# A change to a kernel

A Trainium2 kernel in raw Bass. Each change is traced through the code before it is run; then its result is given, and at the end why.

## The inputs

From the reference program:

~~~python
kernel_name = 'mk_gnn_preln_d1_gnn_r8_bfe1f3'
_drawn_inputs = setup_inputs
def setup_inputs(seed: int=0):
    np.random.seed(seed)
    _w = jnp.asarray
    def _rec_inputs():
        import jax
        import jax.numpy as jnp
        _gk = jax.random.key(seed)
        x = -0.000202 + 1 * jax.random.normal(jax.random.fold_in(_gk, 1), (6250, 128), jnp.float32)
        src = jax.random.randint(jax.random.fold_in(_gk, 2), (100000,), 0, 6250, jnp.int32)
        dst = jax.random.randint(jax.random.fold_in(_gk, 3), (100000,), 0, 6250, jnp.int32)
        _o = jnp.argsort(dst, stable=True)
        src = src[_o]
        dst = dst[_o]
        edge_attr_64 = 0.000189758 + 1.00013 * jax.random.normal(jax.random.fold_in(_gk, 11), (100000, 64), jnp.float32)
        return (x, src, dst, edge_attr_64)
    x, src, dst, edge_attr_64 = _rec_inputs()
    def _L0_gnn_setup():
        import jax, jax.numpy as jnp
        import numpy as np
        NODE_DIM, EDGE_DIM, OUT_DIM = (128, 64, 128)
        N_NODES, N_EDGES = (6250, 100000)
        key = jax.random.key(seed)
        ks = jax.random.split(key, 12)
        x = jax.random.normal(ks[0], (N_NODES, NODE_DIM), dtype=jnp.float32)
        edge_index = jax.random.randint(ks[1], (2, N_EDGES), 0, N_NODES, dtype=jnp.int64)
        edge_attr = jax.random.normal(ks[2], (N_EDGES, EDGE_DIM), dtype=jnp.float32)
        s = 0.05
        W1 = jax.random.normal(ks[3], (NODE_DIM + EDGE_DIM, OUT_DIM), dtype=jnp.float32) * s
        b1 = jnp.zeros((OUT_DIM,), dtype=jnp.float32)
        W2 = jax.random.normal(ks[4], (OUT_DIM, OUT_DIM), dtype=jnp.float32) * s
        b2 = jnp.zeros((OUT_DIM,), dtype=jnp.float32)
        Wm = jax.random.normal(ks[5], (OUT_DIM, OUT_DIM), dtype=jnp.float32) * s
        bm = jnp.zeros((OUT_DIM,), dtype=jnp.float32)
        Wx = jax.random.normal(ks[6], (OUT_DIM, OUT_DIM), dtype=jnp.float32) * s
        bx = jnp.zeros((OUT_DIM,), dtype=jnp.float32)
        Ws = jax.random.normal(ks[7], (OUT_DIM, OUT_DIM), dtype=jnp.float32) * s
        bs = jnp.zeros((OUT_DIM,), dtype=jnp.float32)
        return {'x': x, 'edge_index': edge_index, 'edge_attr': edge_attr, 'W1': W1, 'b1': b1, 'W2': W2, 'b2': b2, 'Wm': Wm, 'bm': bm, 'Wx': Wx, 'bx': bx, 'Ws': Ws, 'bs': bs}
    _L0_gnn_all = _L0_gnn_setup()
    _L0_gnn_in = {k: v for k, v in _L0_gnn_all.items() if k in ('W1', 'b1', 'W2', 'b2', 'Wm', 'bm', 'Wx', 'bx', 'Ws', 'bs')}
    del _L0_gnn_all
    return {'x': x, 'src': src, 'dst': dst, 'edge_attr_64': edge_attr_64, 'L0_gnn_W1': _L0_gnn_in['W1'], 'L0_gnn_b1': _L0_gnn_in['b1'], 'L0_gnn_W2': _L0_gnn_in['W2'], 'L0_gnn_b2': _L0_gnn_in['b2'], 'L0_gnn_Wm': _L0_gnn_in['Wm'], 'L0_gnn_bm': _L0_gnn_in['bm'], 'L0_gnn_Wx': _L0_gnn_in['Wx'], 'L0_gnn_bx': _L0_gnn_in['bx'], 'L0_gnn_Ws': _L0_gnn_in['Ws'], 'L0_gnn_bs': _L0_gnn_in['bs']}
def setup_inputs(seed=0):
    import zlib
    import numpy as np
    out = dict(_drawn_inputs(seed))
    spreads = {'L0_gnn_b1': (0.0, 0.1),
     'L0_gnn_b2': (0.0, 0.1),
     'L0_gnn_bm': (0.0, 0.1),
     'L0_gnn_bx': (0.0, 0.1),
     'L0_gnn_bs': (0.0, 0.1)}
    factors = {}
    for name, (base, spread) in spreads.items():
        noise = np.random.default_rng([zlib.crc32(name.encode()), seed]).standard_normal(out[name].shape)
        drawn = base * np.exp(spread * noise) if base else spread * noise
        out[name] = jnp.asarray(drawn.astype(out[name].dtype))
    for name, factor in factors.items():
        out[name] = (out[name] * factor).astype(out[name].dtype)
    return out
~~~

## The kernel

This version passes the check below. Parts that the changes do not touch are left out, as marked.

~~~python
from contextlib import ExitStack
import concourse.bass as bass
from concourse import mybir
F32 = mybir.dt.float32
BF16 = mybir.dt.bfloat16
I32 = mybir.dt.int32
ALU = mybir.AluOpType
ACT = mybir.ActivationFunctionType
AX = mybir.AxisListType
P = 128
BIG = 1e30
EPS = 1e-5
def at_least(engine, semaphore, value, alone=False):
    if isinstance(value, int) and value <= 0:
        return
    engine.wait_ge(semaphore, value)
    if alone:
        engine.nop(nofuse=True)
U = 4
def rolled(engine, n, order):
    least, most = min(o for _, o in order), max(o for _, o in order)
    first = -(least // U) * U + U
    last = n - most
    last -= (last - first) % U
    def at(t):
        for step, o in order:
            if 0 <= t + o < n:
                step((t + o) // U, (t + o) % U)
    for t in range(-most, first):
        at(t)
    with engine.Fori(first // U, last // U) as i:
        for k in range(U):
            for step, o in order:
                step(i + (k + o) // U, (k + o) % U)
    for t in range(last, n - least):
        at(t)
def gnn_kernel(nc, x, dst, edge, W1, b1, W2, b2, Wm, bm, Wx, bx, Ws, bs, out):
    N, F = x.shape
    E, FE = edge.shape
    assert F == P and 2 * FE == P
    L = 4
    NPP = -(-N // P)
    FULL = N // NPP
    REST = N - FULL * NPP
    EVEN = FULL // 16 * 16
    CHUNKS = E // L
    T = -(-(CHUNKS + NPP * P) // P)
    PREP = T // U
    BS = 250
    NB = E // BS
    assert FULL == P - 1 and E % BS == 0 and E % L == 0 and T <= 256 and NPP <= PREP
    utab = nc.dram_tensor("utab", (NPP * P, F), F32, kind="Internal").ap()
    rtab = nc.dram_tensor("rtab", (T * P, 2 * F), F32, kind="Internal").ap()
    chunk_rows = edge.rearrange("(c l) f -> c (l f)", l=L)
    search_rows = dst.rearrange("(a b) -> a b", b=BS)
    def node_rows(a):
        whole = a[0:FULL * NPP, :].rearrange("(p b) f -> p b f", b=NPP)
        return ((0, EVEN, NPP, whole[0:EVEN]), (EVEN, FULL, NPP, whole[EVEN:FULL]),
                (FULL, FULL + 1, REST, a[FULL * NPP:N, :].rearrange("(p b) f -> p b f", b=REST)))
    with ExitStack() as ctx:
        def sb(name, shape, dt=F32):
            return ctx.enter_context(nc.sbuf_tensor(name, shape, dt))
        def sem(name):
            return ctx.enter_context(nc.semaphore(name))
        bank = [ctx.enter_context(nc.psum_tensor(f"bank{i}", [P, 512], F32)) for i in range(8)]
# ... lines 66 to 74 left out
        iotab = sb("iotab", [P, 256], BF16)
# ... lines 76 to 85 left out
        xs = sb("xs", [P, PREP, F])
# ... lines 87 to 101 left out
        some = sb("some", [P, PREP])
        edge_i = sb("edge_i", [P, 2, NPP], I32)
        edge_f = sb("edge_f", [P, 2, NPP])
        chunk_i = sb("chunk_i", [P, 2, NPP], I32)
        chunk_f = sb("chunk_f", [P, 2, NPP])
        place_i = sb("place_i", [P, 2, NPP], I32)
        place_f = sb("place_f", [P, 2, NPP])
        slot_f = sb("slot_f", [P, 2, NPP])
        slot_i = sb("slot_i", [P, 2, NPP], I32)
        tile_i = sb("tile_i", [P, 2, NPP], I32)
        tile_f = sb("tile_f", [P, 2, NPP])
        lane_i = sb("lane_i", [P, 2, NPP], I32)
        lane_f = sb("lane_f", [P, 2, NPP])
        mark = sb("mark", [P, 2, NPP])
        slots_l = sb("slots_l", [P, NPP])
        others = sb("others", [P, NPP])
        slotf = sb("slotf", [P, T])
        sloti = sb("sloti", [P, T], I32)
        starts = sb("starts", [P, T], BF16)
        goes_on = sb("goes_on", [P, T], BF16)
        before = sb("before", [P, T])
        after = sb("after", [P, T])
        total = sb("total", [P, T])
# ... lines 125 to 131 left out
        base = sb("base", [1, T])
        base_i = sb("base_i", [1, T], I32)
        s_rel = sb("s_rel", [P, T], BF16)
        row = sb("row", [P, 1])
        row_i = sb("row_i", [P, 1], I32)
        stage = ctx.enter_context(ExitStack())
        def ring(name, shape, dt=F32):
            return stage.enter_context(nc.sbuf_tensor(name, shape, dt))
        last_i = ring("last_i", [1, NB], I32)
        last_f = ring("last_f", [1, NB])
        lasts = ring("lasts", [P, NB])
        found = ring("found", [P, NPP + 1, BS], I32)
        half_less_node = ring("half_less_node", [P, NPP + 1])
        signs = ring("signs", [P, NPP + 1])
        junk = ring("junk", [P, U, NB])
        junk2 = ring("junk2", [P, U, NB])
        lane_hot = ring("lane_hot", [P, U, 2, P], BF16)
        tile_hot = ring("tile_hot", [P, U, 2, T], BF16)
        hn = ring("hn", [P, U, F])
        hT = ring("hT", [P, U, F])
        x_in = sem("x_in")
        w_in = sem("w_in")
        last_in = sem("last_in")
        zeroed = sem("zeroed")
        const_done = sem("const_done")
        pool_chain = sem("pool_chain")
        dve_chain = sem("dve_chain")
        lasts_ready = sem("lasts_ready")
        lasts_bc = sem("lasts_bc")
        lasts_done = sem("lasts_done")
# ... lines 162 to 171 left out
        wT_done = sem("wT_done")
        w2o_done = sem("w2o_done")
        w1u_done = sem("w1u_done")
        h_done = sem("h_done")
        h_turned = sem("h_turned")
        hT_done = sem("hT_done")
        uv_done = sem("uv_done")
        u_read = sem("u_read")
        v_read = sem("v_read")
        hot_done = sem("hot_done")
        hot_used = sem("hot_used")
        starts_done = sem("starts_done")
        prefix_done = sem("prefix_done")
        base_done = sem("base_done")
        base_bc = sem("base_bc")
        utab_out = sem("utab_out")
        chain = [0]
        def link(dve, instruction):
            chain[0] += 1
            instruction.then_inc(dve_chain, 1)
            dve.wait_ge(dve_chain, chain[0])
        HALF = (NPP + 1) // 2
        X_DMAS, W_DMAS = 3, 13
        with nc.Block() as block:
            @block.sync
            def _(sp):
                sp.dma_start(last_i[:, :], search_rows[:, BS - 1:BS].rearrange("a b -> b a"),
                             allow_slow_non_contiguous=True).then_inc(last_in, 16)
                sp.wait_ge(zeroed, 1)
                for p0, p1, nb, rows in node_rows(x):
                    sp.dma_start(xs[p0:p1, 0:nb, :], rows).then_inc(x_in, 16)
                sp.dma_start(w1u[:, 0, :], W1[0:F, :]).then_inc(w_in, 16)
                sp.dma_start(w2[:, :], W2).then_inc(w_in, 16)
                for o, a in enumerate((Ws, Wm, Wx)):
                    sp.dma_start(wo[:, o, :], a).then_inc(w_in, 16)
                for o, a in enumerate((b1, b2)):
                    sp.dma_start(b12[:, o:o + 1], a.rearrange("(f a) -> f a", a=1)).then_inc(w_in, 16)
                for t, a in ((b1r[:, :], b1), (bor[:, 0, :], bm), (bor[:, 1, :], bx), (bor[:, 2, :], bs)):
                    sp.dma_start(t, a.rearrange("(a f) -> a f", a=1).broadcast_to([P, F])).then_inc(w_in, 16)
                sp.dma_start(w1b[0:FE, 0, :], W1[F:F + FE, :]).then_inc(w_in, 16)
                sp.dma_start(w1b[FE:P, 1, :], W1[F:F + FE, :]).then_inc(w_in, 16)
                sp.wait_ge(u_read, NPP)
                sp.dma_start(utab.rearrange("(p b) f -> p b f", b=NPP), us[:, :, :]).then_inc(utab_out, 16)
                sp.wait_ge(utab_out, 16)
            @block.scalar
            def _(act):
                act.wait_ge(lasts_done, 1)
                def add_signs(i, k):
                    j = U * i + k
                    b = bass.ds(j + HALF, 1)
                    at_least(act, signs_step, j - 1)
                    nc.scalar.activation(junk2[:, k, :], lasts[:, :], ACT.Sign, bias=half_less_node[:, b],
                                         accum_out=signs[:, b]).then_inc(signs_step, 1)
                rolled(act, NPP + 1 - HALF, [(add_signs, 0)])
                act.wait_ge(w_step, 1)
                nc.scalar.activation(w_turned[:, :, :], ps_r[:, 0:2 * P], ACT.Copy).then_inc(wT_done, 1)
                act.wait_ge(w_step, 2)
                nc.scalar.activation(w2o[:, :, :], ps_z[1][:, 0:3 * F], ACT.Copy).then_inc(w2o_done, 1)
                act.wait_ge(w_step, 3)
                nc.scalar.activation(w1u[:, 1, :], ps_r[:, 0:F], ACT.Copy)
                nc.scalar.activation(bv[:, :, :], ps_r[:, F:3 * F], ACT.Copy).then_inc(w1u_done, 1)
                act.wait_ge(var_done, 1)
                nc.scalar.activation(sd[:, 0, :], sd[:, 1, :], ACT.Sqrt).then_inc(sd_done, 1)
                act.wait_ge(rstd_done, 1)
                def normalise(i, k):
                    b = U * i + k
                    at_least(act, h_turned, b - U + 1)
                    nc.scalar.activation(hn[:, k, :], xs[:, bass.ds(b, 1), :], ACT.Relu, scale=rstd[:, bass.ds(b, 1)],
                                         bias=shift[:, bass.ds(b, 1)]).then_inc(h_done, 1)
                def take_h(i, k):
                    b = U * i + k
                    at_least(act, h_turned, b + 1)
                    at_least(act, uv_done, b - U + 1)
                    nc.scalar.activation(hT[:, k, :], ps_t[k % 2][:, 0:F], ACT.Copy).then_inc(hT_done, 1)
                def take_v(i, k):
                    b = U * i + k
                    at_least(act, u_read, b + 1)
                    nc.scalar.activation(vs[:, bass.ds(b, 1), :], ps_m[k % 2][:, F:2 * F], ACT.Copy).then_inc(v_read, 1)
                rolled(act, NPP, [(take_h, 0), (normalise, 2), (take_v, -2)])
            @block.gpsimd
            def _(pool):
                nc.gpsimd.iota(nodei[:, :], pattern=[[1, NPP + 1]], base=0, channel_multiplier=NPP)
                nc.gpsimd.memset(ones[:, :], 1.0).then_inc(const_done, 1)
                nc.gpsimd.memset(xs[:, REST:PREP, :], 0.0)
                nc.gpsimd.memset(w1b[:, :, :], 0.0).then_inc(zeroed, 1)
                nc.gpsimd.iota(iota_i[:, :], pattern=[[1, 256]], base=0, channel_multiplier=0)
                nc.gpsimd.iota(sloti[:, :], pattern=[[P, T]], base=0, channel_multiplier=1)
                nc.gpsimd.memset(ident[:, :], 0.0)
                nc.gpsimd.memset(identb[:, :], 0.0)
                nc.gpsimd.memset(neg_ident[:, :], 0.0)
                nc.gpsimd.memset(onesb[:, :], 1.0)
                nc.gpsimd.iota(row_i[:, :], pattern=[[1, 1]], base=0, channel_multiplier=1)
                nc.gpsimd.memset(zeros[:, :], 0.0)
                nc.gpsimd.memset(vs[:, NPP:PREP, :], 0.0)
                nc.gpsimd.memset(count[:, NPP:PREP], 0.0)
                nc.gpsimd.memset(some[:, NPP:PREP], 0.0)
                nc.gpsimd.memset(tri[:, :], 1.0).then_inc(pool_chain, 1)
                pool.wait_ge(pool_chain, 1)
                for m, v in ((ident, 1.0), (identb, 1.0), (neg_ident, -BIG)):
                    nc.gpsimd.affine_select(out=m[:, :], in_=m[:, :], compare_op=ALU.not_equal, fill=v, base=0,
                                            pattern=[[-1, P]], channel_multiplier=1)
                nc.gpsimd.affine_select(out=tri[:, :], in_=tri[:, :], compare_op=ALU.is_ge, fill=0.0, base=0,
                                        pattern=[[1, P]], channel_multiplier=-1).then_inc(const_done, 1)
                pool.wait_ge(coarse_done, 1)
                def find_block(i, k):
                    b = U * i + k
                    if not (isinstance(i, int) and i == 0):
                        pool.wait_ge(found_in[k], 16 * i)
                    pool.indirect_dma_start(
                        out=found[:, b, :], out_offset=None, in_=search_rows,
                        in_offset=bass.IndirectOffsetOnAxis(ap=coarse_i[:, b:b + 1], axis=0)
                    ).then_inc(found_in[k], 16)
                for b in range(NPP + 1):
                    find_block(b // U, b % U)
            @block.tensor
            def _(pe):
                pe.wait_ge(const_done, 1)
                pe.wait_ge(lasts_ready, 1)
                nc.tensor.matmul(ps_z[0][:, 0:NB], ones[0:1, :], last_f[0:1, :], start=True,
                                 stop=True).then_inc(lasts_bc, 1)
                pe.wait_ge(const_done, 2)
                pe.wait_ge(w_in, 16 * W_DMAS)
                nc.tensor.transpose(ps_r[:, 0:P], w2[:, :], ident[:, :])
                nc.tensor.transpose(ps_r[:, P:2 * P], w1u[:, 0, :], ident[:, :]).then_inc(w_step, 1)
                pe.wait_ge(wT_done, 1)
                nc.tensor.matmul(ps_z[1][:, 0:3 * F], w_turned[:, 0, :], wo[:, :, :], start=True,
                                 stop=True).then_inc(w_step, 1)
                pe.wait_ge(w2o_done, 1)
                b1_rows, b2_rows = (b12[:, o:o + 1].broadcast_to([P, P]) for o in range(2))
                nc.tensor.matmul(ps_r[:, 0:F], w_turned[:, 1, :], w2o[:, 2, :], start=True, stop=True)
                nc.tensor.matmul(ps_r[:, F:2 * F], b1_rows, w2o[:, 2, :], start=True, stop=False)
                nc.tensor.matmul(ps_r[:, F:2 * F], b2_rows, wo[:, 2, :], start=False, stop=False)
                nc.tensor.matmul(ps_r[:, F:2 * F], b2_rows, wo[:, 1, :], start=False, stop=True)
                nc.tensor.matmul(ps_r[:, 2 * F:3 * F], b2_rows, wo[:, 0, :], start=True,
                                 stop=True).then_inc(w_step, 1)
                pe.wait_ge(w1u_done, 1)
                def turn_h(i, k):
                    b = U * i + k
                    at_least(pe, h_done, b + 1)
                    at_least(pe, hT_done, b - 1)
                    nc.tensor.transpose(ps_t[k % 2][:, 0:F], hn[:, k, :], ident[:, :]).then_inc(h_turned, 1)
                def uv_product(i, k):
                    b = U * i + k
                    at_least(pe, hT_done, b + 1)
                    at_least(pe, v_read, b - 1)
                    nc.tensor.matmul(ps_m[k % 2][:, 0:2 * F], hT[:, k, :], w1u[:, :, :], start=True, stop=False,
                                     skip_group_check=True)
                    nc.tensor.matmul(ps_m[k % 2][:, F:2 * F], ones[0:1, :], bv[0:1, 0, :], start=False, stop=True,
                                     skip_group_check=True).then_inc(uv_done, 1)
                rolled(pe, NPP, [(turn_h, 1), (uv_product, 0)])
                def add_nodes(i, k):
                    b = U * i + k
                    at_least(pe, hot_done, b + 1)
                    is_int = isinstance(b, int)
                    for j, marks in enumerate((ps_mask, ps_z[0])):
                        last = nc.tensor.matmul(marks[:, 0:T], lane_hot[:, k, j, :], tile_hot[:, k, j, :],
                                                start=is_int and b == 0, stop=is_int and b == NPP - 1)
                    last.then_inc(hot_used, 1)
                rolled(pe, NPP, [(add_nodes, 0)])
                pe.wait_ge(starts_done, 1)
                nc.tensor.matmul(ps_r[:, 0:T], tri[:, :], starts[:, :], start=True, stop=True)
                nc.tensor.matmul(ps_r[:, 256:256 + T], onesb[:, :], starts[:, :], start=True,
                                 stop=True).then_inc(prefix_done, 1)
                pe.wait_ge(base_done, 1)
                nc.tensor.matmul(ps_z[1][:, 0:T], ones[0:1, :], base[0:1, :], start=True, stop=True).then_inc(base_bc, 1)
            @block.vector
            def _(dve):
# ... lines 339 to 347 left out
                def count_blocks(i, k):
                    b = U * i + k
                    at_least(dve, coarse_step, b - 1)
                    v.tensor_scalar(junk[:, k, :], lasts[:, :], nodef[:, bass.ds(b, 1)], 0.0, ALU.is_lt, ALU.add,
                                    accum_out=coarse[:, bass.ds(b, 1)]).then_inc(coarse_step, 1)
                rolled(dve, HALF, [(count_blocks, 0)])
                dve.wait_ge(signs_step, NPP + 1 - HALF)
# ... lines 355 to 360 left out
                def row_stats(i, k):
                    b = bass.ds(U * i + k, 1)
                    v.bn_stats(stats[:, b, :], xs[:, b, :]).then_inc(stats_done, 1)
                rolled(dve, NPP, [(row_stats, 0)])
                dve.wait_ge(stats_done, NPP)
                for b in range(NPP):
                    last = v.bn_aggr(mv[:, b, :], stats[:, b, :])
                link(dve, last)
                v.tensor_scalar(sd[:, 1, :], mv[:, :, 1], EPS, None, ALU.add).then_inc(var_done, 1)
                dve.wait_ge(sd_done, 1)
                link(dve, v.reciprocal(sd[:, 2, :], sd[:, 0, :]))
# ... lines 372 to 375 left out
                link(dve, v.tensor_tensor(shift[:, :], mv[:, :, 0], rstd[:, :], ALU.mult))
                v.tensor_scalar(shift[:, :], shift[:, :], -1.0, None, ALU.mult).then_inc(rstd_done, 1)
                v.tensor_copy(row[:, :], row_i[:, :])
                dve.wait_ge(const_done, 2)
# ... lines 380 to 384 left out
                def add_b1(i, k):
                    at_least(dve, uv_done, U * i + k + 1)
                    v.tensor_tensor(us[:, bass.ds(U * i + k, 1), :], ps_m[k % 2][:, 0:F], b1r[:, :],
                                    ALU.add).then_inc(u_read, 1)
                def count_edges(i, k):
                    b = U * i + k
                    dve.wait_ge(found_in[k], 16 * i + 16)
                    at_least(dve, fine_step, b - 1)
                    v.tensor_scalar(junk[:, k, 0:BS], found[:, bass.ds(b, 1), :], nodef[:, bass.ds(b, 1)], 0.0,
                                    ALU.is_lt, ALU.add, accum_out=fine[:, bass.ds(b, 1)]).then_inc(fine_step, 1)
                rolled(dve, NPP, [(count_edges, 0), (add_b1, 0)])
                count_edges(NPP // U, NPP % U)
# ... lines 397 to 409 left out
                v.tensor_scalar(some[:, 0:NPP], count[:, 0:NPP], 0.0, None, ALU.is_gt)
                link(dve, v.tensor_copy(chunk_f[:, :, :], chunk_i[:, :, :]))
                for j in range(2):
                    last = v.tensor_tensor(slot_f[:, j, :], chunk_f[:, j, :], nodef[:, 0:NPP], ALU.add)
                link(dve, last)
                v.tensor_scalar(mark[:, 0, :], place_f[:, 0, :], 1.0, None, ALU.add)
                link(dve, v.tensor_copy(slot_i[:, :, :], slot_f[:, :, :]))
                v.tensor_scalar(tile_i[:, :, :], slot_i[:, :, :], 7, None, ALU.logical_shift_right)
                v.tensor_scalar(lane_i[:, :, :], slot_i[:, :, :], P - 1, None, ALU.bitwise_and)
                link(dve, v.tensor_tensor(mark[:, 1, :], place_f[:, 1, :], some[:, 0:NPP], ALU.add))
                v.tensor_scalar(mark[:, 1, :], mark[:, 1, :], -1.0, float(L), ALU.mult, ALU.add)
                v.tensor_copy(tile_f[:, :, :], tile_i[:, :, :])
                link(dve, v.tensor_copy(lane_f[:, :, :], lane_i[:, :, :]))
                def one_hots(i, k):
                    b = bass.ds(U * i + k, 1)
                    at_least(dve, hot_used, U * i + k - U + 1)
                    for j in range(2):
                        v.tensor_scalar(lane_hot[:, k, j, :], iotab[:, 0:P], lane_f[:, j, b], None, ALU.is_equal)
                        last = v.tensor_scalar(tile_hot[:, k, j, :], iotab[:, 0:T], tile_f[:, j, b], mark[:, j, b],
                                               ALU.is_equal, ALU.mult)
                    last.then_inc(hot_done, 1)
                rolled(dve, NPP, [(one_hots, 0)])
                v.reciprocal(rcount[:, :], rcount[:, :])
                link(dve, v.tensor_tensor(slots_l[:, :], slot_f[:, 1, :], slot_f[:, 0, :], ALU.subtract))
                link(dve, v.tensor_scalar(slots_l[:, :], slots_l[:, :], 1.0, float(L), ALU.add, ALU.mult))
                v.tensor_tensor(others[:, :], slots_l[:, :], count[:, 0:NPP], ALU.subtract)
                dve.wait_ge(hot_used, NPP)
                v.tensor_scalar(starts[:, :], ps_mask[:, 0:T], 0.0, None, ALU.is_gt).then_inc(starts_done, 1)
                v.tensor_scalar(before[:, :], ps_mask[:, 0:T], -1.0, 0.0, ALU.add, ALU.max)
                v.tensor_copy(after[:, :], ps_z[0][:, 0:T])
                dve.wait_ge(starts_done, 1)
                v.tensor_scalar(goes_on[:, :], starts[:, :], -1.0, 1.0, ALU.mult, ALU.add)
                dve.wait_ge(prefix_done, 1)
                link(dve, v.tensor_copy(total[:, :], ps_r[:, 256:256 + T]))
# ... lines 444 to 446 left out
                link(dve, v.tensor_tensor(s_node[:, :], upto[:, :], ps_r[:, 0:T], ALU.add))
                v.tensor_scalar(base[0:1, :], s_node[0:1, :], float(NPP * P - P), None, ALU.min).then_inc(base_done, 1)
                link(dve, v.tensor_tensor(upto[:, :], slotf[:, :], s_node[:, :], ALU.subtract))
                v.tensor_scalar(s_index[:, :], upto[:, :], float(CHUNKS - 1), None, ALU.min)
# ... lines 451 to 495 left out
        AHEAD = 3
        def upto_last(t):
            return min(t, T) if isinstance(t, int) else t
        with nc.Block() as block:
            @block.gpsimd
            def _(pool):
                def take_index(i, k):
                    t = U * i + k
                    if not (isinstance(i, int) and i == 0):
                        pool.wait_ge(ea_in[k], 16 * i)
                    nc.gpsimd.tensor_copy(idx[:, k, :], s_index[:, bass.ds(t, 1)]).then_inc(idx_done, 1)
                def gather(i, k):
                    t = U * i + k
                    at_least(pool, idx_done, t + 1)
                    at_least(pool, turned, t - U + 1, alone=True)
                    pool.indirect_dma_start(
                        out=ea[:, k, :], out_offset=None, in_=chunk_rows,
                        in_offset=bass.IndirectOffsetOnAxis(ap=idx[:, k, :], axis=0)
                    ).then_inc(ea_in[k], 16)
                def sum_edges(i, k):
                    t = U * i + k
                    at_least(pool, rp_done, t + 1)
                    nc.gpsimd.tensor_tensor(half[:, k, :, :], rp[:, k, 0:2, :], rp[:, k, 2:4, :],
                                            ALU.add).then_inc(half_done, 1)
                    at_least(pool, half_done, t + 1)
                    at_least(pool, scan_done, t - U + 1)
                    nc.gpsimd.tensor_tensor(rsum[:, k, :], half[:, k, 0, :], half[:, k, 1, :],
                                            ALU.add).then_inc(rsum_done, 1)
                rolled(pool, T, [(take_index, 4), (sum_edges, 0), (gather, 4)])
            @block.tensor
            def _(pe):
                def spread(i, k):
                    t = U * i + k
                    at_least(pe, scan_done, t - 5)
                    at_least(pe, sel_done, t)
                    nc.tensor.matmul(ps_mask[:, 2 * P:3 * P], s_rel[:, bass.ds(t, 1)].broadcast_to([P, P]),
                                     identb[:, :], start=True, stop=True).then_inc(spread_done, 1)
                def turn(i, k):
                    t = U * i + k
                    at_least(pe, ea_done, t + 1)
                    pe.wait_ge(uw_in[k], 16 * i + 16)
                    at_least(pe, sel_done, t + 1)
                    at_least(pe, eaT_done, t - 1)
                    nc.tensor.transpose(ps_t[k % 2][:, 0:P], ea[:, k, 0:P], ident[:, :])
                    nc.tensor.transpose(ps_t[k % 2][:, P:2 * P], ea[:, k, P:2 * P], ident[:, :])
                    nc.tensor.matmul(ps_t[k % 2][:, 2 * P:3 * P], uw[:, k, :], sel[:, k, :], start=True,
                                     stop=True).then_inc(turned, 1)
                def edge_product(i, k):
                    t = U * i + k
                    at_least(pe, eaT_done, t + 1)
                    at_least(pe, rp_done, t - 1)
                    z = ps_z[k % 2].rearrange("f (j r s) -> f j r s", j=L // 2, r=2)
                    for r in range(2):
                        last = nc.tensor.matmul(z[:, :, r, :], w1b[:, r, :], eaT[:, k, :, :], start=True, stop=True)
                    last.then_inc(z_done, 1)
                def message(i, k):
                    t = U * i + k
                    at_least(pe, rp_done, t + 1)
                    at_least(pe, mred_done, t - 1)
                    nc.tensor.matmul(ps_m[k % 2][:, :], w2[:, :], rp[:, k, :, :], start=True, stop=False,
                                     skip_group_check=True)
                    for l in range(L):
                        last = nc.tensor.matmul(ps_m[k % 2][:, l * P:(l + 1) * P],
                                                inv[:, bass.ds(t, 1), l].broadcast_to([P, P]),
                                                neg_ident[:, :], start=False, stop=l == L - 1,
                                                skip_group_check=True)
                    last.then_inc(m_done, 1)
                def masks(i, k):
                    t = U * i + k
                    at_least(pe, scan_done, t)
                    at_least(pe, sel_done, upto_last(t + AHEAD + 2))
                    nc.tensor.matmul(ps_mask[:, 0:P], starts[:, bass.ds(t, 1)].broadcast_to([P, P]),
                                     neg_ident[:, :], start=True, stop=True)
                    nc.tensor.matmul(ps_mask[:, P:2 * P], goes_on[:, bass.ds(t, 1)].broadcast_to([P, P]),
                                     identb[:, :], start=True, stop=True).then_inc(mask_done, 1)
                def turn_scans(i, k):
                    t = U * i + k
                    at_least(pe, scan_done, t + 1)
                    at_least(pe, rT_done, t)
                    nc.tensor.transpose(ps_r[:, 0:P], smax[:, k, :], ident[:, :])
                    nc.tensor.transpose(ps_r[:, P:2 * P], ssum[:, k, :], ident[:, :]).then_inc(r_turned, 1)
                rolled(pe, T, [(masks, -2), (spread, AHEAD), (turn, 1), (edge_product, 0), (message, -1),
                               (turn_scans, -3)])
            @block.scalar
            def _(act):
                def zero_others(i, k):
                    t = U * i + k
                    act.wait_ge(ea_in[k], 16 * i + 16)
                    for l in range(L):
                        last = nc.scalar.activation(ea[:, k, l * FE:(l + 1) * FE], ea[:, k, l * FE:(l + 1) * FE],
                                                    ACT.Copy, scale=own[:, bass.ds(t, 1), l])
                    last.then_inc(ea_done, 1)
                def take_turned(i, k):
                    t = U * i + k
                    at_least(act, turned, t + 1)
                    at_least(act, z_done, t - U + 1)
                    at_least(act, rp_done, t - U + 1)
                    nc.scalar.activation(eaT[:, k, :, :], ps_t[k % 2][:, 0:2 * P], ACT.Copy)
                    nc.scalar.activation(nuT[:, k, :], ps_t[k % 2][:, 2 * P:3 * P], ACT.Copy,
                                         scale=-1.0).then_inc(eaT_done, 1)
                def take_rows(i, k):
                    t = U * i + k
                    at_least(act, r_turned, t + 1)
                    at_least(act, rows_out[k], 16 * i)
                    nc.scalar.activation(rT[:, k, :], ps_r[:, 0:2 * P], ACT.Copy).then_inc(rT_done, 1)
                rolled(act, T, [(take_turned, 1), (zero_others, 2), (take_rows, -3)])
            @block.sync
            def _(sp):
                def load_u(i, k):
                    t = U * i + k
                    at_least(sp, turned, t - U + 1)
                    first = sp.value_load(base_i[0:1, bass.ds(t, 1)], min_val=0, max_val=NPP * P - P)
                    sp.dma_start(uw[:, k, :], utab[bass.ds(first, P), :]).then_inc(uw_in[k], 16)
                def store(i, k):
                    t = U * i + k
                    at_least(sp, rT_done, t + 1)
                    sp.dma_start(rtab[bass.ds(t * P, P), :], rT[:, k, :]).then_inc(rows_out[k], 16)
                rolled(sp, T, [(load_u, 3), (store, -3)])
                for k in range(U):
                    sp.wait_ge(rows_out[k], 16 * ((T - k + U - 1) // U))
            @block.vector
            def _(dve):
                v = nc.vector
                def select_nodes(i, k):
                    t = U * i + k
                    at_least(dve, spread_done, t + 1)
                    at_least(dve, turned, t - U + 1)
                    v.tensor_scalar(sel[:, k, :], ps_mask[:, 2 * P:3 * P], row[:, :], None,
                                    ALU.is_equal).then_inc(sel_done, 1)
                def relu_less_u(i, k):
                    t = U * i + k
                    at_least(dve, z_done, t + 1)
                    at_least(dve, m_done, t - U + 1)
                    at_least(dve, rsum_done, t - U + 1)
                    v.tensor_tensor(rp[:, k, :, :], ps_z[k % 2].rearrange("f (l s) -> f l s", l=L),
                                    nuT[:, k:k + 1, :].broadcast_to([P, L, P]), ALU.max).then_inc(rp_done, 1)
                def reduce_message(i, k):
                    t = U * i + k
                    at_least(dve, m_done, t + 1)
                    at_least(dve, scan_done, t - U + 1)
                    v.tensor_reduce(mred[:, k, :], ps_m[k % 2].rearrange("f (l s) -> f s l", l=L), AX.X,
                                    ALU.max).then_inc(mred_done, 1)
                def scan(i, k):
                    t = U * i + k
                    at_least(dve, rsum_done, t + 1)
                    at_least(dve, mask_done, t + 1)
                    at_least(dve, spread_done, upto_last(t + AHEAD + 3))
                    at_least(dve, mred_done, t + 1)
                    at_least(dve, scan_done, t)
                    at_least(dve, r_turned, t - U + 1)
                    first, before = isinstance(t, int) and t == 0, (k - 1) % U
                    v.tensor_tensor_scan(out=ssum[:, k, :], data0=ps_mask[:, P:2 * P], data1=rsum[:, k, :],
                                         initial=0.0 if first else ssum[:, before, P - 1:P], op0=ALU.mult,
                                         op1=ALU.add)
                    v.tensor_tensor_scan(out=smax[:, k, :], data0=ps_mask[:, 0:P], data1=mred[:, k, :],
                                         initial=-BIG if first else smax[:, before, P - 1:P], op0=ALU.add,
                                         op1=ALU.max).then_inc(scan_done, 1)
                def prepare(i, k):
                    if isinstance(i, int) and i >= PREP or k == 0:
                        return
                    b = bass.ds(i, 1)
                    at_least(dve, prepared, 3 * i + k - 1)
                    if k == 1:
                        v.tensor_tensor(xs[:, b, :], xs[:, b, :], bor[:, 0:1, :], ALU.add).then_inc(prepared, 1)
                    elif k == 2:
                        v.scalar_tensor_tensor(xs[:, b, :], vs[:, b, :], some[:, b], xs[:, b, :], ALU.mult,
                                               ALU.add).then_inc(prepared, 1)
                    else:
                        v.scalar_tensor_tensor(xs[:, b, :], bv[:, 1:2, :], count[:, b], xs[:, b, :], ALU.mult,
                                               ALU.add).then_inc(prepared, 1)
                rolled(dve, T, [(select_nodes, AHEAD), (scan, -2), (relu_less_u, 0), (reduce_message, -1),
                                (prepare, 0)])
        stage.close()
        rg = ring("rg", [P, U, 2 * F])
        ridx = ring("ridx", [P, U, 1], I32)
        ru = ring("ru", [P, U, F])
        sm = ring("sm", [P, U, 2, F])
        smT = ring("smT", [P, U, 2, P])
        ob = ring("ob", [P, U, F])
        rg_in = [sem(f"rg_in{k}") for k in range(U)]
        ridx_done = sem("ridx_done")
        ru_done = sem("ru_done")
        max_done = sem("max_done")
        sum_mid = sem("sum_mid")
        sum_done = sem("sum_done")
        sm_turned = sem("sm_turned")
        smT_done = sem("smT_done")
        o_done = sem("o_done")
        o_mid = sem("o_mid")
        o_ready = sem("o_ready")
        out_out = sem("out_out")
        ps_s, ps_o = bank[0:2], bank[2:4]
        with nc.Block() as block:
            @block.gpsimd
            def _(pool):
                def gather(i, k):
                    b = U * i + k
                    if not (isinstance(i, int) and i == 0):
                        pool.wait_ge(rg_in[k], 16 * i)
                    nc.gpsimd.tensor_copy(ridx[:, k, :], slot_i[:, 1, bass.ds(b, 1)]).then_inc(ridx_done, 1)
                    at_least(pool, ridx_done, b + 1)
                    at_least(pool, max_done, b - U + 1)
                    at_least(pool, sum_done, b - U + 1, alone=True)
                    pool.indirect_dma_start(
                        out=rg[:, k, :], out_offset=None, in_=rtab,
                        in_offset=bass.IndirectOffsetOnAxis(ap=ridx[:, k, :], axis=0)
                    ).then_inc(rg_in[k], 16)
                rolled(pool, NPP, [(gather, 0)])
            @block.scalar
            def _(act):
                def others_relu(i, k):
                    b = U * i + k
                    at_least(act, sum_done, b - U + 1)
                    nc.scalar.activation(ru[:, k, :], us[:, bass.ds(b, 1), :], ACT.Relu,
                                         scale=others[:, bass.ds(b, 1)]).then_inc(ru_done, 1)
                def drop_empty(i, k):
                    b = U * i + k
                    act.wait_ge(rg_in[k], 16 * i + 16)
                    at_least(act, sm_turned, b - U + 1)
                    nc.scalar.activation(sm[:, k, 1, :], rg[:, k, 0:F], ACT.Copy,
                                         scale=some[:, bass.ds(b, 1)]).then_inc(max_done, 1)
                def take_turned(i, k):
                    b = U * i + k
                    at_least(act, sm_turned, b + 1)
                    at_least(act, o_done, b - U + 1)
                    nc.scalar.activation(smT[:, k, :, :], ps_s[k % 2][:, 0:2 * P], ACT.Copy).then_inc(smT_done, 1)
                rolled(act, NPP, [(others_relu, 2), (drop_empty, 1), (take_turned, 0)])
            @block.tensor
            def _(pe):
                def turn(i, k):
                    b = U * i + k
                    at_least(pe, sum_done, b + 1)
                    at_least(pe, max_done, b + 1)
                    at_least(pe, smT_done, b - 1)
                    nc.tensor.transpose(ps_s[k % 2][:, 0:P], sm[:, k, 0, :], ident[:, :])
                    nc.tensor.transpose(ps_s[k % 2][:, P:2 * P], sm[:, k, 1, :], ident[:, :]).then_inc(sm_turned, 1)
                def outputs(i, k):
                    b = U * i + k
                    at_least(pe, smT_done, b + 1)
                    at_least(pe, o_ready, b - 1)
                    nc.tensor.matmul(ps_o[k % 2][:, 0:2 * F], smT[:, k, 0, :], w2o[:, 0:2, :], start=True, stop=False,
                                     skip_group_check=True)
                    nc.tensor.matmul(ps_o[k % 2][:, 0:F], smT[:, k, 1, :], wo[:, 2, :], start=False, stop=True,
                                     skip_group_check=True).then_inc(o_done, 1)
                rolled(pe, NPP, [(turn, 1), (outputs, 0)])
            @block.vector
            def _(dve):
                v = nc.vector
                def sum_relu(i, k):
                    b = U * i + k
                    dve.wait_ge(rg_in[k], 16 * i + 16)
                    at_least(dve, sm_turned, b - U + 1)
                    v.scalar_tensor_tensor(sm[:, k, 0, :], us[:, bass.ds(b, 1), :], slots_l[:, bass.ds(b, 1)],
                                           rg[:, k, F:2 * F], ALU.mult, ALU.add).then_inc(sum_mid, 1)
                def less_others(i, k):
                    b = U * i + k
                    at_least(dve, sum_mid, b + 1)
                    at_least(dve, ru_done, b + 1)
                    v.tensor_tensor(sm[:, k, 0, :], sm[:, k, 0, :], ru[:, k, :], ALU.subtract).then_inc(sum_done, 1)
                def add_mean(i, k):
                    b = U * i + k
                    at_least(dve, o_done, b + 1)
                    v.scalar_tensor_tensor(ob[:, k, :], ps_o[k % 2][:, F:2 * F], rcount[:, bass.ds(b, 1)],
                                           xs[:, bass.ds(b, 1), :], ALU.mult, ALU.add).then_inc(o_mid, 1)
                def add_rest(i, k):
                    b = U * i + k
                    at_least(dve, o_mid, b + 1)
                    v.tensor_tensor(xs[:, bass.ds(b, 1), :], ob[:, k, :], ps_o[k % 2][:, 0:F],
                                    ALU.add).then_inc(o_ready, 1)
                rolled(dve, NPP, [(sum_relu, 2), (add_mean, -1), (less_others, 2), (add_rest, -1)])
            @block.sync
            def _(sp):
                sp.wait_ge(o_ready, NPP)
                for p0, p1, nb, rows in node_rows(out):
                    sp.dma_start(rows, xs[p0:p1, 0:nb, :]).then_inc(out_out, 16)
                sp.wait_ge(out_out, 16 * 3)
_INS = ["x", "dst", "edge_attr_64", "L0_gnn_W1", "L0_gnn_b1", "L0_gnn_W2", "L0_gnn_b2", "L0_gnn_Wm", "L0_gnn_bm",
        "L0_gnn_Wx", "L0_gnn_bx", "L0_gnn_Ws", "L0_gnn_bs"]
def kernel(**inputs):
    import numpy as np
    import concourse.bacc as bacc
    from concourse.bass_utils import run_bass_kernel_spmd
    nc = bacc.Bacc("TRN2", target_bir_lowering=False, num_devices=1)
    arrays, args = {}, []
    for name in _INS:
        a = np.ascontiguousarray(inputs[name])
        arrays[f"in_{name}"] = a
        args.append(nc.dram_tensor(f"in_{name}", a.shape, mybir.dt.from_np(a.dtype), kind="ExternalInput").ap())
    args.append(nc.dram_tensor("out_0", inputs["x"].shape, F32, kind="ExternalOutput").ap())
    gnn_kernel(nc, *args)
    r = run_bass_kernel_spmd(nc, [arrays], core_ids=[0])
    return r.results[0]["out_0"]
~~~

## The check

Each version is built for the chip and then run in the instruction-level simulator with its race detector on. The run must end, and the outputs must be finite and agree with the reference within bounds. A version can fail by a data race, a semaphore race, a deadlock, NaN or inf, wrong values, a read of memory that it has not written, or a refusal by the build. The simulator fills memory that was never written with NaN and refuses most reads of bytes that still belong to an earlier tile.

## Change 1, to the kernel above

~~~diff
--- before.py
+++ after.py
@@ -46,6 +46,7 @@
     CHUNKS = E // L
     T = -(-(CHUNKS + NPP * P) // P)
     PREP = T // U
+    HOTS = -(-NPP // U)
     BS = 250
     NB = E // BS
     assert FULL == P - 1 and E % BS == 0 and E % L == 0 and T <= 256 and NPP <= PREP
@@ -111,7 +112,7 @@
         tile_i = sb("tile_i", [P, 2, NPP], I32)
         tile_f = sb("tile_f", [P, 2, NPP])
         lane_i = sb("lane_i", [P, 2, NPP], I32)
-        lane_f = sb("lane_f", [P, 2, NPP])
+        lane_f = sb("lane_f", [P, 2, HOTS * U])
         mark = sb("mark", [P, 2, NPP])
         slots_l = sb("slots_l", [P, NPP])
         others = sb("others", [P, NPP])
@@ -140,15 +141,16 @@
         last_i = ring("last_i", [1, NB], I32)
         last_f = ring("last_f", [1, NB])
         lasts = ring("lasts", [P, NB])
-        found = ring("found", [P, NPP + 1, BS], I32)
         half_less_node = ring("half_less_node", [P, NPP + 1])
         signs = ring("signs", [P, NPP + 1])
         junk = ring("junk", [P, U, NB])
         junk2 = ring("junk2", [P, U, NB])
-        lane_hot = ring("lane_hot", [P, U, 2, P], BF16)
         tile_hot = ring("tile_hot", [P, U, 2, T], BF16)
         hn = ring("hn", [P, U, F])
         hT = ring("hT", [P, U, F])
+        with nc.sbuf_tensor("found", [P, NPP + 1, BS], I32) as found:
+            pass
+        lane_hot = ring("lane_hot", [P, 2, HOTS * U, P], BF16)
         x_in = sem("x_in")
         w_in = sem("w_in")
         last_in = sem("last_in")
@@ -178,7 +180,9 @@
         uv_done = sem("uv_done")
         u_read = sem("u_read")
         v_read = sem("v_read")
-        hot_done = sem("hot_done")
+        lane_done = sem("lane_done")
+        lane_hot_done = sem("lane_hot_done")
+        tile_hot_done = sem("tile_hot_done")
         hot_used = sem("hot_used")
         starts_done = sem("starts_done")
         prefix_done = sem("prefix_done")
@@ -247,7 +251,7 @@
                     b = U * i + k
                     at_least(act, u_read, b + 1)
                     nc.scalar.activation(vs[:, bass.ds(b, 1), :], ps_m[k % 2][:, F:2 * F], ACT.Copy).then_inc(v_read, 1)
-                rolled(act, NPP, [(take_h, 0), (normalise, 2), (take_v, -2)])
+                rolled(act, NPP, [(take_h, 1), (normalise, 3), (take_v, -1)])
             @block.gpsimd
             def _(pool):
                 nc.gpsimd.iota(nodei[:, :], pattern=[[1, NPP + 1]], base=0, channel_multiplier=NPP)
@@ -265,6 +269,7 @@
                 nc.gpsimd.memset(vs[:, NPP:PREP, :], 0.0)
                 nc.gpsimd.memset(count[:, NPP:PREP], 0.0)
                 nc.gpsimd.memset(some[:, NPP:PREP], 0.0)
+                nc.gpsimd.memset(lane_f[:, :, NPP:], 0.0)
                 nc.gpsimd.memset(tri[:, :], 1.0).then_inc(pool_chain, 1)
                 pool.wait_ge(pool_chain, 1)
                 for m, v in ((ident, 1.0), (identb, 1.0), (neg_ident, -BIG)):
@@ -283,6 +288,14 @@
                     ).then_inc(found_in[k], 16)
                 for b in range(NPP + 1):
                     find_block(b // U, b % U)
+                pool.wait_ge(lane_done, 1)
+                with pool.Fori(0, HOTS) as i:
+                    b = bass.ds(U * i, U)
+                    for j in range(2):
+                        last = nc.gpsimd.tensor_tensor(
+                            lane_hot[:, j, b, :], iotab[:, 0:P].unsqueeze(1).broadcast_to([P, U, P]),
+                            lane_f[:, j, b].unsqueeze(2).broadcast_to([P, U, P]), ALU.is_equal)
+                    last.then_inc(lane_hot_done, 1)
             @block.tensor
             def _(pe):
                 pe.wait_ge(const_done, 1)
@@ -318,13 +331,14 @@
                                      skip_group_check=True)
                     nc.tensor.matmul(ps_m[k % 2][:, F:2 * F], ones[0:1, :], bv[0:1, 0, :], start=False, stop=True,
                                      skip_group_check=True).then_inc(uv_done, 1)
-                rolled(pe, NPP, [(turn_h, 1), (uv_product, 0)])
+                rolled(pe, NPP, [(turn_h, 2), (uv_product, 0)])
                 def add_nodes(i, k):
                     b = U * i + k
-                    at_least(pe, hot_done, b + 1)
+                    at_least(pe, tile_hot_done, b + 1)
+                    at_least(pe, lane_hot_done, i + 1)
                     is_int = isinstance(b, int)
                     for j, marks in enumerate((ps_mask, ps_z[0])):
-                        last = nc.tensor.matmul(marks[:, 0:T], lane_hot[:, k, j, :], tile_hot[:, k, j, :],
+                        last = nc.tensor.matmul(marks[:, 0:T], lane_hot[:, j, bass.ds(b, 1), :], tile_hot[:, k, j, :],
                                                 start=is_int and b == 0, stop=is_int and b == NPP - 1)
                     last.then_inc(hot_used, 1)
                 rolled(pe, NPP, [(add_nodes, 0)])
@@ -419,16 +433,16 @@
                 link(dve, v.tensor_tensor(mark[:, 1, :], place_f[:, 1, :], some[:, 0:NPP], ALU.add))
                 v.tensor_scalar(mark[:, 1, :], mark[:, 1, :], -1.0, float(L), ALU.mult, ALU.add)
                 v.tensor_copy(tile_f[:, :, :], tile_i[:, :, :])
-                link(dve, v.tensor_copy(lane_f[:, :, :], lane_i[:, :, :]))
-                def one_hots(i, k):
+                v.tensor_copy(lane_f[:, :, 0:NPP], lane_i[:, :, :]).then_inc(lane_done, 1)
+                dve.wait_ge(lane_done, 1)
+                def tile_hots(i, k):
                     b = bass.ds(U * i + k, 1)
                     at_least(dve, hot_used, U * i + k - U + 1)
                     for j in range(2):
-                        v.tensor_scalar(lane_hot[:, k, j, :], iotab[:, 0:P], lane_f[:, j, b], None, ALU.is_equal)
                         last = v.tensor_scalar(tile_hot[:, k, j, :], iotab[:, 0:T], tile_f[:, j, b], mark[:, j, b],
                                                ALU.is_equal, ALU.mult)
-                    last.then_inc(hot_done, 1)
-                rolled(dve, NPP, [(one_hots, 0)])
+                    last.then_inc(tile_hot_done, 1)
+                rolled(dve, NPP, [(tile_hots, 0)])
                 v.reciprocal(rcount[:, :], rcount[:, :])
                 link(dve, v.tensor_tensor(slots_l[:, :], slot_f[:, 1, :], slot_f[:, 0, :], ALU.subtract))
                 link(dve, v.tensor_scalar(slots_l[:, :], slots_l[:, :], 1.0, float(L), ALU.add, ALU.mult))
@@ -666,14 +680,12 @@
                 rolled(dve, T, [(select_nodes, AHEAD), (scan, -2), (relu_less_u, 0), (reduce_message, -1),
                                 (prepare, 0)])
         stage.close()
-        rg = ring("rg", [P, U, 2 * F])
-        ridx = ring("ridx", [P, U, 1], I32)
+        rg = ring("rg", [P, NPP, 2 * F])
         ru = ring("ru", [P, U, F])
         sm = ring("sm", [P, U, 2, F])
         smT = ring("smT", [P, U, 2, P])
         ob = ring("ob", [P, U, F])
         rg_in = [sem(f"rg_in{k}") for k in range(U)]
-        ridx_done = sem("ridx_done")
         ru_done = sem("ru_done")
         max_done = sem("max_done")
         sum_mid = sem("sum_mid")
@@ -688,19 +700,13 @@
         with nc.Block() as block:
             @block.gpsimd
             def _(pool):
-                def gather(i, k):
-                    b = U * i + k
-                    if not (isinstance(i, int) and i == 0):
-                        pool.wait_ge(rg_in[k], 16 * i)
-                    nc.gpsimd.tensor_copy(ridx[:, k, :], slot_i[:, 1, bass.ds(b, 1)]).then_inc(ridx_done, 1)
-                    at_least(pool, ridx_done, b + 1)
-                    at_least(pool, max_done, b - U + 1)
-                    at_least(pool, sum_done, b - U + 1, alone=True)
+                for b in range(NPP):
+                    if b >= U:
+                        pool.wait_ge(rg_in[b % U], 16 * (b // U))
                     pool.indirect_dma_start(
-                        out=rg[:, k, :], out_offset=None, in_=rtab,
-                        in_offset=bass.IndirectOffsetOnAxis(ap=ridx[:, k, :], axis=0)
-                    ).then_inc(rg_in[k], 16)
-                rolled(pool, NPP, [(gather, 0)])
+                        out=rg[:, b, :], out_offset=None, in_=rtab,
+                        in_offset=bass.IndirectOffsetOnAxis(ap=slot_i[:, 1, b:b + 1], axis=0)
+                    ).then_inc(rg_in[b % U], 16)
             @block.scalar
             def _(act):
                 def others_relu(i, k):
@@ -712,7 +718,7 @@
                     b = U * i + k
                     act.wait_ge(rg_in[k], 16 * i + 16)
                     at_least(act, sm_turned, b - U + 1)
-                    nc.scalar.activation(sm[:, k, 1, :], rg[:, k, 0:F], ACT.Copy,
+                    nc.scalar.activation(sm[:, k, 1, :], rg[:, bass.ds(b, 1), 0:F], ACT.Copy,
                                          scale=some[:, bass.ds(b, 1)]).then_inc(max_done, 1)
                 def take_turned(i, k):
                     b = U * i + k
@@ -746,7 +752,7 @@
                     dve.wait_ge(rg_in[k], 16 * i + 16)
                     at_least(dve, sm_turned, b - U + 1)
                     v.scalar_tensor_tensor(sm[:, k, 0, :], us[:, bass.ds(b, 1), :], slots_l[:, bass.ds(b, 1)],
-                                           rg[:, k, F:2 * F], ALU.mult, ALU.add).then_inc(sum_mid, 1)
+                                           rg[:, bass.ds(b, 1), F:2 * F], ALU.mult, ALU.add).then_inc(sum_mid, 1)
                 def less_others(i, k):
                     b = U * i + k
                     at_least(dve, sum_mid, b + 1)
@@ -765,10 +771,14 @@
                 rolled(dve, NPP, [(sum_relu, 2), (add_mean, -1), (less_others, 2), (add_rest, -1)])
             @block.sync
             def _(sp):
-                sp.wait_ge(o_ready, NPP)
-                for p0, p1, nb, rows in node_rows(out):
-                    sp.dma_start(rows, xs[p0:p1, 0:nb, :]).then_inc(out_out, 16)
-                sp.wait_ge(out_out, 16 * 3)
+                stored = 0
+                for b0, b1_ in ((0, REST), (REST, NPP)):
+                    sp.wait_ge(o_ready, b1_)
+                    for p0, p1, nb, rows in node_rows(out):
+                        if nb > b0:
+                            sp.dma_start(rows[:, b0:b1_, :], xs[p0:p1, b0:b1_, :]).then_inc(out_out, 16)
+                            stored += 1
+                sp.wait_ge(out_out, 16 * stored)
 _INS = ["x", "dst", "edge_attr_64", "L0_gnn_W1", "L0_gnn_b1", "L0_gnn_W2", "L0_gnn_b2", "L0_gnn_Wm", "L0_gnn_bm",
         "L0_gnn_Wx", "L0_gnn_bx", "L0_gnn_Ws", "L0_gnn_bs"]
 def kernel(**inputs):
~~~

### Trace

1. Hunks in the diff's order.
 - `HOTS = -(-NPP // U)` is new, and `lane_f` becomes `[P, 2, HOTS * U]`.
 - `found` is opened and closed at the end of the rings. `lane_hot` `[P, 2, HOTS * U, P]` BF16 follows it.
 - `hot_done` gives way to `lane_done`, `lane_hot_done` and `tile_hot_done`.
 - ACT offsets become `take_h` 1, `normalise` 3, `take_v` -1. PE's `turn_h` becomes 2.
 - Pool gains a memset of `lane_f[:, :, NPP:]` and a 13-trip loop writing `lane_hot`.
 - `add_nodes` reads `lane_hot[:, j, bass.ds(b, 1), :]` and has a second wait.
 - DVE keeps only the tile hots.
 - Last block: `rg` becomes `[P, NPP, 2 * F]`, `ridx` is gone, the gathers are unrolled over `slot_i`, and readers index `rg` by b.
 - The output is stored in two column parts.

2. Constants. N=6250 gives NPP=49, FULL=127, REST=6250-6223=27 and EVEN=112. CHUNKS=25000, so T=ceil(31272/128)=245 and PREP=61. HOTS=13 and HOTS*U=52. NB=400.

3. Space. `found` takes 50*250*4=50000 bytes per partition and `lane_hot` 2*52*128*2=26624. Closed before `lane_hot` opens, `found` can share its bytes, and the first stage's peak falls by the old 2048-byte `lane_hot`. In the last stage, `rg` is 49*256*4=50176, and with ru 2048, sm 4096, smT 4096 and ob 2048 comes to 62464. The first stage's printed rings add up to about 76 KB (50000 found, 12800 the two junks, 4800 lasts and its sources, 3920 tile_hot, 4096 hn and hT, 400 small). The last stage stays below a peak the kernel already held, and `lane_f` adds only 24 bytes.

4. Is a byte of `found` still in use when Pool writes `lane_hot` over it? Gathers b=0..49 write `found`. DVE's `count_edges` waits `found_in[k]` for `16 * i + 16` on each, the last being `count_edges(12, 1)`, b=49. All gathers have therefore landed before DVE goes past. Pool waits `lane_done` 1, set by the copy into `lane_f`. That copy comes after many `link` waits on DVE, whose queue is strict FIFO by the Trainium skill's PSUM page, and after the reads of `found`. The lines between, 397 to 409, are left out. The values of `lane_f` come from the counts, and several completion waits on `dve_chain` lie in between. Every printed reader of `found` is before `lane_done`, so the overlay is ordered.

5. Inputs of the Pool loop. `iotab` columns 0..127 hold integers exact in BF16; their writing line is left out, but the old `one_hots` read them at the same point on DVE. The `lane_done` increment follows that point's preceding links. `lane_f` columns 0..48 come from DVE and 49..51 from the Pool memset, which precedes the `pool_chain` wait. Trip 0 reads columns 0..3, trip 6 reads 24..27, trip 12 reads 48..51, inside 52. Both inputs broadcast to `[128,4,128]`, as does the output slice. All operands are in SBUF, which Pool may use. `is_equal` of a BF16 and an FP32 stream in a Pool `tensor_tensor` computes in fp32 on the ordinary path. The Trainium skill does not list which compares Pool takes, so a small doubt stays.

6. Does PE read `lane_hot` early? Group i is complete at `lane_hot_done` i+1, incremented by the j=1 instruction. The j=0 write is earlier on the same engine, and each core owns its partitions, finishing its share in order; completion needs all eight. `add_nodes` for b=0 waits 1, b=25 (i=6) waits 7, b=48 waits 13, the final count. `rolled` with offset 0 does t=0..3, then i=1..11, then t=48. The stationary operand is `[P,1,P]` with 128 weights, one dim of size 1. The partition dim is still dim 0.

7. `tile_hot` has four slots. `tile_hots` waits `hot_used` b-3, so b=4 waits for `add_nodes(0)`. PE waits `tile_hot_done` b+1. The `link` removed after `lane_f` also covered `tile_f` and `mark`; `dve.wait_ge(lane_done, 1)` stands in the same place on the last of them. `chain` counts only calls of `link`, so its numbers remain consistent.

8. Can the shifted offsets lock ACT and PE? ACT trip t: `take_h(t+1)` needs `h_turned` t+2, i.e. `turn_h(t+1)` of PE trip t-1. `normalise(t+3)` needs `h_turned` t. `take_v(t-1)` needs `u_read` t, hence `uv_product(t-1)` of PE trip t-1. PE trip t: `turn_h(t+2)` needs `h_done` t+3, given in ACT trip t-1, and `hT_done` t+1, likewise. `uv_product(t)` needs `hT_done` t+1 and `v_read` t-1, both by ACT trip t-1. Each needs only trips before t of the other. First trips: ACT -3 normalises 0, PE -2 turns 0, ACT -1 takes it. DVE's `count_edges` depends on Pool, which by then needs only `coarse_done`. There is no cycle.

9. Ranges. For ACT, least=-1 and most=3 give first=8 and last=44: t=-3..7, i=2..10, then t=44..49, so `take_v(48)` occurs at 49. For PE, first=4 and last=44: t=-2..3, i=1..10, then 44..48. Slot reuse is by b-based waits: `turn_h(b)` waits for `take_h(b-2)`, `uv_product(b)` for `take_v(b-2)`, which itself follows `add_b1(b-2)`. Banks stay ordered.

10. Last block's gathers. The `max_done`, `sum_done` and `ridx_done` waits go, along with slot reuse: each b has its own 1 KiB in `rg`. Offsets `slot_i[:, 1, b:b+1]` are `[P,1]` I32 from the first block, the form `coarse_i` takes. On each semaphore, b=4 waits 16 and b=48 waits 192, so only one gather per semaphore is in flight and the DMA page's shared-semaphore warning is met. Readers wait 16*i+16 before touching column b; b=48 waits 208, the final count. Old bytes under `rg` belonged in part to the previous block, whose `ea_in`, `uw_in` and `rows_out` are all waited.

11. Stores. At `o_ready` 27 columns 0..26 are final; three DMAs read them while DVE writes columns 27 up, disjoint bytes. At 49, `nb > 27` selects two segments and skips the 27-column one, already whole. `stored`=5, final wait 80=5*16. DRAM slices `rows[:, 0:27, :]` and `rows[:, 27:49, :]` cover 49 rows per partition.

12. Weighing. The riskiest new access is Pool writing `lane_hot` over `found`; `pool.wait_ge(lane_done, 1)` after all `found_in` waits closes it. What remains is acceptance of the Pool compare and the three-dim stationary operand. No fault was found, so the forecast is that the version passes.

Verdict before the run: it passes the check (chance of passing: 80 in 100).

### Result

The version was refused by the build.

~~~text
AssertionError: tensor_tensor on nc.gpsimd: is_equal with in0 dt.bfloat16, in1 dt.float32 and out dt.bfloat16 has no Pool-engine datapath: with a floating-point out the Pool engine runs only pow, or add, subtract and mult on floating-point inputs (neuron-cc: NCC_IBIR766 "the Pool engine only supports pow/add/subtract/mult for float TensorTensor", or NCC_IXCG966 / NCC_IXCG083 when in0 is a 32- or 64-bit integer); use nc.vector.tensor_tensor
  line 795, in kernel: gnn_kernel(nc, *args)
  line 255, in gnn_kernel: @block.gpsimd
  line 295, in _: last = nc.gpsimd.tensor_tensor(
~~~

## Trying a fix

Step 5 let `is_equal` through as ordinary fp32 work on Pool and left only a small doubt. Line 295 is that instruction: BF16 `iotab`, FP32 `lane_f`, BF16 `lane_hot`. The message allows a Pool `tensor_tensor` with a floating-point output only pow, add, subtract and mult. The repair needs an instruction form that compares against a per-partition scalar, still on Pool.

~~~diff
--- before.py
+++ after.py
@@ -291,9 +291,9 @@
                 pool.wait_ge(lane_done, 1)
                 with pool.Fori(0, HOTS) as i:
-                    b = bass.ds(U * i, U)
-                    for j in range(2):
-                        last = nc.gpsimd.tensor_tensor(
-                            lane_hot[:, j, b, :], iotab[:, 0:P].unsqueeze(1).broadcast_to([P, U, P]),
-                            lane_f[:, j, b].unsqueeze(2).broadcast_to([P, U, P]), ALU.is_equal)
+                    for k in range(U):
+                        b = bass.ds(U * i + k, 1)
+                        for j in range(2):
+                            last = nc.gpsimd.tensor_scalar(lane_hot[:, j, b, :], iotab[:, 0:P], lane_f[:, j, b], None,
+                                                           ALU.is_equal)
                     last.then_inc(lane_hot_done, 1)
             @block.tensor
~~~

The refused two-tensor compare becomes the `tensor_scalar` form that the old `one_hots` used on DVE, one column at a time. Thirteen trips of eight instructions write 52 columns, and only the last of each trip increments `lane_hot_done`, so PE's counts up to 13 stay right. Space does not change. The main risk is that Pool refuses this compare too; a smaller one is the overlay of `lane_hot` on `found`, not yet run. Passing is more likely than not. Chance of passing: 73 in 100.

The patched version passed the check.

The run confirms that Pool builds and runs the compare as `tensor_scalar` with a per-partition scalar, that the overlay of `lane_hot` on `found` passes, and that the whole kernel's values agree; the patched version was not run on a chip. The patch cures the fault and keeps the lane hots on Pool. It gives up the form that made four columns per instruction: eight instructions a trip replace two. The scalar form on Pool is one repair and not the only one: the message itself names `nc.vector.tensor_tensor`, which would take the compare back to DVE. No other printed place needs mending.

## Why change 1 failed

The rule that decides comes from the build's message: a Pool `tensor_tensor` with a floating-point output runs only pow, or add, subtract and mult on floating-point inputs. The refusal falls on the instruction while the loop body is being built, so no wait, slot or address could have avoided it. Before the change the same compare was a `tensor_scalar` on DVE, with one column of `lane_f` as its per-partition scalar. The rule limits the two-tensor form: the patched version makes the compare on Pool with that scalar form, and it builds.

On a chip. The build refuses this version, so no program exists and nothing reaches a chip.

The trace in hindsight. Step 5 went wrong in taking how numbers are computed as evidence that the compare exists on the engine. Step 12 named "acceptance of the Pool compare" again and still ranked it below the overlay of `lane_hot` on `found`, which the patched version keeps and which passed.

The printed code held the warning. The old compare was `v.tensor_scalar` on DVE, and the only Pool `tensor_tensor` calls in the printed part of the passing kernel, in `sum_edges`, use `ALU.add`. The change altered both the engine and the instruction form of the compare, and no printed Pool `tensor_tensor` showed a compare with a float output. Moving the engine alone was enough for the aim.

The recounted numbers hold: HOTS=13, 26624 bytes for `lane_hot`, 62464 for the last stage, loop ranges 8 to 44 and 4 to 44, and a final store wait of 80.

To carry over. When a change moves an elementwise operation to Pool as `tensor_tensor`, check the operation itself with its input and output dtypes: with a float output pow builds, and so do add, subtract and mult on float inputs, but a compare does not. A rule of that kind belongs to the instruction form, so a compare against one value per partition may still build as `tensor_scalar`. An open doubt about whether an instruction is accepted outranks ordering risks that have been closed.
